# A change to a kernel

A Trainium2 kernel in raw Bass. Each change is traced through the code before it is run; then its result is given, and at the end why.

## The inputs

From the reference program:

~~~python
kernel_name = 'mk_decoder_preln_d1_seqx_r4_377f78'
~~~

The reference program's inputs, by name, type and shape:

~~~text
x: float32 [16, 128, 512]
ctx_1024: float32 [16, 128, 256]
fside_BxSx2_0: float32 [16, 128, 2]
L0_attn_Wq: float32 [512, 2048]
L0_attn_Wk: float32 [512, 2048]
L0_attn_Wv: float32 [512, 2048]
L0_attn_Wo: float32 [2048, 512]
L0_attn_bo: float32 [512]
L0_xattn_Wq: float32 [512, 512]
L0_xattn_Wkv: float32 [256, 1024]
L0_xattn_Wout: float32 [512, 512]
L0_xattn_bout: float32 [512]
L0_ffn_gate_up_packed: int32 [2816, 64]
L0_ffn_gate_up_scales: float16 [4, 2816]
L0_ffn_down_packed: int32 [512, 176]
L0_ffn_down_scales: float16 [11, 512]
~~~

## The kernel

This version passes the check below. Parts that the changes do not touch are left out, as marked.

~~~python
import math
from contextlib import ExitStack
import concourse.bass as bass
from concourse import mybir
F32 = mybir.dt.float32
F32R = mybir.dt.float32r
F16 = mybir.dt.float16
I32 = mybir.dt.int32
U32 = mybir.dt.uint32
BF16 = mybir.dt.bfloat16
ALU = mybir.AluOpType
ACT = mybir.ActivationFunctionType
# ... lines 13 to 17 left out
def done(n):
    return START + 1 + n
# ... lines 20 to 26 left out
class LayerNorm:
# ... lines 28 to 52 left out
        at = self.parts[i]
# ... lines 54 to 58 left out
        at = self.parts[i]
# ... lines 60 to 62 left out
    def factors(self, dve, i):
        at = self.parts[i]
        dve.wait_ge(self.rstd_done, i + 1)
        dve.scalar_tensor_tensor(self.shift[:, at], self.mean_var[:, at, 0], -1.0, self.rstd[:, at], ALU.mult,
                                 ALU.mult).then_inc(self.shift_done, 1)
    def normalise_first(self, dve):
        dve.wait_ge(self.rstd_done, 1)
        dve.tensor_scalar(self.normed[:, 0, :], self.x[:, 0, :], self.mean_var[:, 0, 0:1], self.rstd[:, 0:1], ALU.subtract,
                          ALU.mult).then_inc(self.norm_done, 1)
    def normalise(self, act, b):
        act.wait_ge(self.shift_done, self.part_of(b))
        if b >= 2:
            act.wait_ge(self.turned, b - 1)
        act.activation(self.normed[:, b % 2, :], self.x[:, b, :], ACT.Identity, bias=self.shift[:, b:b + 1],
                       scale=self.rstd[:, b:b + 1]).then_inc(self.norm_done, 1)
# ... lines 78 to 88 left out
        at = slice(None), slice(None), slice(b * P, (b + 1) * P)
# ... lines 90 to 92 left out
def linear_attention(nc, block, sems, even, raw, x, stats, ident, ones, minus_half, x_dram, Wq, Wk, Wv, Wo, bo,
                     normed, attention_after):
    D, INNER = Wq.shape
    KT = D // P
    NB = x.shape[1]
# ... lines 98 to 157 left out
    attention = attention_after(weights_ready, kv_done, y_done, y_added)
# ... lines 159 to 186 left out
    def _(pool):
# ... lines 188 to 205 left out
        def split_group(g, gg):
            pool.wait_ge(raw_in, g * 64)
            pool.wait_ge(y_done, done((g - 2) * NB + NB - 1))
            for n, (raw, w) in enumerate(split_parts[gg]):
                pool.tensor_tensor(w[0][:, :, :], raw, ones[:, :].unsqueeze(2).to_broadcast(list(raw.shape)), ALU.mult)\
# ... lines 211 to 221 left out
    def _(act):
# ... lines 223 to 229 left out
        ln.normalise(act, 1)
        first_high(1)
        ln.high(act, 1, ln_ps)
        ln.normalise(act, 2)
        act.wait_ge(first_q_in, 16)
        first_high(2)
        ln.normalise(act, 3)
# ... lines 237 to 255 left out
        def first_steps():
            for s in range(NB):
                turns = TURNS.get(s, ())
                if turns:
                    ln.normalise(act, turns[0])
# ... lines 261 to 265 left out
                if len(turns) > 1:
                    ln.high(act, turns[0], ln_ps)
                    ln.normalise(act, turns[1])
# ... lines 269 to 412 left out
    def _(dve):
# ... lines 414 to 446 left out
        def divide(n, p):
# ... lines 448 to 454 left out
            dve.tensor_tensor(o_rows[p][:, :, :], num_heads[:, :, 0:HD],
                              inv[p][:, :, :].to_broadcast([P, HG, HD]), ALU.mult).then_inc(o_scaled, 1)
# ... lines 457 to 509 left out
        attention.normalise(dve, 0)
# ... lines 511 to 515 left out
        attention.normalise(dve, 1)
# ... lines 517 to 519 left out
class CrossAttention:
    def __init__(self, nc, ctx, sems, even, raw, early, linear, x, stats, ident, ones, minus_half, ctx_dram, pos, Wq, Wkv,
# ... lines 522 to 530 left out
        self.KT, self.CT = D // P, Wkv.shape[0] // P
        self.NB = x.shape[1]
# ... lines 533 to 535 left out
        KT, CT, NB, H, HD, SLOT = self.KT, self.CT, self.NB, self.H, self.HD, self.SLOT
# ... lines 537 to 639 left out
        self.out_done = sem("out_done")
        self.added = sem("added")
        self.measured = sem("measured")
# ... lines 643 to 664 left out
    def turn_x(self, pe, m):
        pe.wait_ge(self.normed_done, done(m))
        pe.wait_ge(self.added, done(m - 4))
# ... lines 668 to 699 left out
    def turn_last_k(self, pe, j):
        m = self.NB - 1
        pe.wait_ge(self.k_lo, done(m))
        if j == 0:
            pe.wait_ge(self.q_copied, done(m))
            pe.wait_ge(self.added, done(m - 3))
# ... lines 706 to 761 left out
    def turn_attn(self, pe, n, projected):
# ... lines 763 to 765 left out
        else:
            pe.wait_ge(self.added, done(n - 1))
# ... lines 768 to 771 left out
    def project_out(self, pe, n, tiles):
# ... lines 773 to 777 left out
        if k == self.KT - 1:
            mm.then_inc(self.out_done, 1)
# ... lines 780 to 903 left out
    def attn_high(self, act, n):
        act.wait_ge(self.attn_turned, done(n))
        act.wait_ge(self.out_done, done(n - 1))
# ... lines 907 to 966 left out
    def normalise(self, dve, m):
        at = slice(m, m + 1) if isinstance(m, int) else bass.ds(m, 1)
        row = self.x[:, at, :].rearrange("p b d -> p (b d)")
        early = isinstance(m, int) and m < 4
        dve.wait_ge(self.rstd_done, 1 + m // 2 if early else 4)
        dve.wait_ge(self.x_turned, done(m - 1))
        dve.tensor_scalar(self.normed[:, :], row, self.mean_var[:, at, 0:1].rearrange("p b e -> p (b e)"),
                          self.rstd[:, at], ALU.subtract, ALU.mult).then_inc(self.normed_done, 1)
    def copy_tables(self, dve, m):
        at = slice(m, m + 1) if isinstance(m, int) else bass.ds(m, 1)
        dve.wait_ge(self.q_rotated, done(m - 1))
        if isinstance(m, int) and m == 0:
            dve.wait_ge(self.trig, 2)
            dve.tensor_scalar(self.sin[:, :, :, :, 0], self.sin[:, :, :, :, 1], -1.0, None, ALU.mult)\
# ... lines 981 to 1019 left out
    def scale_heads(self, dve, b, half):
# ... lines 1021 to 1025 left out
        dve.tensor_tensor(self.attn[:, heads * half:heads * (half + 1), :], self.out_heads[:, :, 0:self.HD],
                          self.inv_sum[:, :, :].to_broadcast([P, heads, self.HD]), ALU.mult).then_inc(self.scaled, 1)
# ... lines 1028 to 1031 left out
    def add_output(self, dve, n):
        at = slice(n, n + 1) if isinstance(n, int) else bass.ds(n, 1)
        row = self.x[:, at, :].rearrange("p b d -> p (b d)")
        dve.wait_ge(self.out_done, done(n))
        dve.wait_ge(self.biased, done(n))
        dve.tensor_tensor(row, row, self.ps_x[:, :], ALU.add).then_inc(self.added, 1)
    def measure_output(self, dve, n):
        at = slice(n, n + 1) if isinstance(n, int) else bass.ds(n, 1)
        row = self.x[:, at, :].rearrange("p b d -> p (b d)")
        dve.wait_ge(self.added, done(n))
        dve.bn_stats(self.stats[:, at, :].rearrange("p b s -> p (b s)"), row).then_inc(self.measured, 1)
# ... lines 1043 to 1046 left out
    def split_weights(self, pool):
        pool.wait_ge(self.linear_y_done, done(self.linear_steps - self.NB - 1))
        for n, w in enumerate((self.wq, self.wkv)):
            pool.wait_ge(self.w_in[n], 16)
            pool.tensor_tensor(w[0], self.raw[n], self.ones[:, :].unsqueeze(2).to_broadcast(list(self.raw[n].shape)),
                               ALU.mult).then_inc(self.w_hi, 1)
            pool.wait_ge(self.w_hi, n + 1)
            pool.tensor_tensor(w[1], self.raw[n], w[0].bitcast(F32), ALU.subtract).then_inc(self.w_lo, 1)
    def vector_step(self, dve, s, p):
# ... lines 1056 to 1058 left out
        if over:
            self.add_output(dve, n - 1)
# ... lines 1061 to 1075 left out
        if project:
            if not isinstance(s, int) or l + 1 < self.NB:
                self.normalise(dve, l + 1)
# ... lines 1079 to 1089 left out
    def rotate(self, pool, which, m):
# ... lines 1091 to 1100 left out
        pool.tensor_tensor(self.by_cos[:, :].rearrange("p (h e) -> p h e", h=self.H), rows, cos, ALU.mult)
        pool.tensor_tensor(self.by_sin[:, :].rearrange("p (h f e) -> p h f e", h=self.H, e=2), swapped, sin, ALU.mult)\
# ... lines 1103 to 1107 left out
    def rotate_first_q(self, dve):
# ... lines 1109 to 1116 left out
        dve.tensor_tensor(by_cos.rearrange("p (h e) -> p h e", h=self.H), rows, cos, ALU.mult)
        dve.tensor_tensor(by_sin.rearrange("p (h f e) -> p h f e", h=self.H, e=2), swapped, sin, ALU.mult)\
# ... lines 1119 to 1122 left out
        at = slice(m, m + 1) if isinstance(m, int) else bass.ds(m, 1)
# ... lines 1124 to 1127 left out
    def pool_step(self, pool, l):
        self.rotate(pool, "k", l)
        self.rotate(pool, "q", l)
        self.add_bias(pool, l)
    def run(self, block):
        NB, H, HD = self.NB, self.H, self.HD
# ... lines 1134 to 1170 left out
        def _(pool):
# ... lines 1172 to 1193 left out
            for l in range(1, 4):
                invert(l)
                self.pool_step(pool, l)
            with pool.Fori(2, NB // 2) as i:
                for p in range(2):
                    self.pool_step(pool, i * 2 + p)
# ... lines 1200 to 1280 left out
        self.logits_t(pe, a, 0, 1)
        self.weigh_values(pe, a, 0, 0)
        self.project_out(pe, z, (0,))
        self.turn_last_k(pe, 3)
        self.project_out(pe, z, (1,))
        ffn.turn_x(pe, 1)
        self.project_out(pe, z, (2, 3))
        self.logits(pe, b, 1, 3)
        self.logits_t(pe, a, 0, 2)
        self.weigh_values(pe, a, 0, 1)
        ffn.turn_x(pe, 2)
        self.turn_out(pe, a, 0)
        self.logits_t(pe, a, 0, 3)
        self.weigh_values(pe, a, 0, 2)
        self.turn_max(pe, b, False)
        ffn.turn_x(pe, 3)
        self.weigh_values(pe, a, 0, 3)
        ffn.turn_gate_up(pe, 0)
        self.turn_out(pe, a, 1)
        ffn.turn_down(pe, 0)
        self.logits_t(pe, b, 1, 0)
        ffn.start_step(pe, 0)
        ffn.group(pe, 0, 0)
        ffn.group(pe, 0, 1)
        self.turn_attn(pe, a, False)
        ffn.turn_gate_up(pe, 1)
        self.logits_t(pe, b, 1, 1)
        self.weigh_values(pe, b, 1, 0)
        ffn.group(pe, 0, 2)
        ffn.group(pe, 0, 3)
        self.project_out(pe, a, (0, 1))
        self.logits_t(pe, b, 1, 2)
        self.weigh_values(pe, b, 1, 1)
        self.project_out(pe, a, (2, 3))
        ffn.group(pe, 0, 4)
        self.turn_out(pe, b, 0)
        ffn.turn_down(pe, 1)
        ffn.group(pe, 0, 5)
        self.logits_t(pe, b, 1, 3)
        self.weigh_values(pe, b, 1, 2)
        ffn.group(pe, 0, 6)
        ffn.group(pe, 0, 7)
        self.weigh_values(pe, b, 1, 3)
        ffn.start_step(pe, 1)
        ffn.group(pe, 1, 0)
        ffn.group(pe, 1, 1)
        self.turn_out(pe, b, 1)
        ffn.turn_gate_up(pe, 2)
        for q in range(2, 5):
            ffn.group(pe, 1, q)
        self.turn_attn(pe, b, False)
        ffn.turn_down(pe, 2)
        for q in range(5, 8):
            ffn.group(pe, 1, q)
        self.project_out(pe, b, range(4))
    def scalar_tail(self, act, ffn):
        b = self.NB - 1
        a, z = b - 1, b - 2
        self.exponential(act, z, 2)
        self.copy_out(act, z, 0)
        self.copy_q_cols(act, b, 1, 0)
        self.copy_k_cols(act, b, 1, 0)
        ffn.copy_scales(act)
        self.exponential(act, z, 3)
        self.copy_max(act, a)
        self.copy_q_cols(act, b, 1, 1)
        self.copy_k_cols(act, b, 1, 1)
        ffn.x_high(act, 0)
        self.copy_out(act, z, 1)
        self.copy_q_cols(act, b, 1, 2)
        self.copy_k_cols(act, b, 1, 2)
        self.exponential(act, a, 0)
        self.copy_v(act, b, 1)
        self.attn_high(act, z)
        self.copy_q_cols(act, b, 1, 3)
        self.exponential(act, a, 1)
        self.copy_k_cols(act, b, 1, 3)
        ffn.x_high(act, 1)
        self.exponential(act, a, 2)
        self.copy_out(act, a, 0)
# ... lines 1361 to 1387 stand in the diff
        self.attn_high(act, b)
# ... lines 1389 to 1396 stand in the diff
        self.add_output(dve, z - 1)
        self.maxima(dve, a, 3)
        self.split_max(dve, a)
        self.measure_output(dve, z - 1)
        ffn.start_vector(dve)
        self.scale_heads(dve, z, 0)
        self.maxima(dve, b, 0)
        ffn.code(dve, 0)
        ffn.x_low(dve, 0)
        self.maxima(dve, b, 1)
        self.scale_heads(dve, z, 1)
        self.maxima(dve, b, 2)
        self.attn_low(dve, z)
        ffn.x_low(dve, 1)
        self.add_output(dve, z)
        self.maxima(dve, b, 3)
        self.split_max(dve, b)
        self.measure_output(dve, z)
        ffn.x_low(dve, 2)
        self.scale_heads(dve, a, 0)
        ffn.code(dve, 1)
        ffn.x_low(dve, 3)
        self.scale_heads(dve, a, 1)
        ffn.down_low(dve, 0)
        self.attn_low(dve, a)
        ffn.add_group(dve, 0, 2)
        ffn.add_group(dve, 0, 3)
        ffn.code(dve, 2)
        self.add_output(dve, a)
        ffn.add_group(dve, 0, 4)
        self.scale_heads(dve, b, 0)
        ffn.down_low(dve, 1)
        ffn.add_group(dve, 0, 5)
        self.measure_output(dve, a)
        ffn.add_group(dve, 0, 6)
        ffn.add_group(dve, 0, 7)
        self.scale_heads(dve, b, 1)
        for q in range(2, 5):
            ffn.add_group(dve, 1, q)
        self.attn_low(dve, b)
        ffn.add_group(dve, 1, 5)
# ... lines 1438 to 1445 stand in the diff
            ffn.ln.variances(dve, q)
        ffn.code(dve, 4)
    BATCHES = (0, 2, 4, 10, 16)
    def load_positions(self, sp):
        sp.dma_start(self.pos[:, :, :], self.pos_dram.rearrange("b t a -> t b a")).then_inc(self.pos_in, 16)
    def start_scalar(self, act):
        start(act, self.ctx_hi, self.x_hi, self.k_copied, self.v_copied, self.q_copied, self.q_cols_done,
              self.max_copied, self.exp_done, self.o_copied, self.attn_hi, self.k_cols_done)
    def start_vector(self, dve):
        start(dve, self.normed_done, self.tables_copied, self.ctx_lo, self.x_lo, self.k_hi, self.k_lo, self.q_hi, self.q_lo,
              self.maxed, self.max_hi, self.max_lo, self.inverted, self.scaled, self.attn_lo, self.added)
    def start_tensor(self, pe):
        start(pe, self.ctx_turned, self.x_turned, self.k_done, self.v_done, self.q_done, self.k_turned,
              self.q_turned, self.logits_done, self.max_turned, self.logits_t_done, self.values_done,
              self.attn_turned, self.out_done, self.o_turned)
    def variances(self, dve, i):
        first, last = self.BATCHES[i:i + 2]
        for b in range(first, last):
            dve.bn_stats(self.stats[:, b, :], self.x[:, b, :]).then_inc(self.stats_done, 1)
        dve.wait_ge(self.stats_done, last)
        for b in range(first, last):
            dve.bn_aggr(self.mean_var[:, b, :], self.stats[:, b, :]).then_inc(self.mean_done, 1)
        dve.wait_ge(self.mean_done, last)
        dve.tensor_scalar(self.var_eps[:, first:last], self.mean_var[:, first:last, 1], EPS_LN, None, ALU.add)\
            .then_inc(self.var_done, 1)
    def angles(self, dve):
        TWO_PI = 2 * math.pi
        dve.wait_ge(self.pos_in, 16)
        steps = [0]
        def stepped(ins):
            ins.then_inc(self.angle_step, 1)
            steps[0] += 1
            dve.wait_ge(self.angle_step, steps[0])
        for f in range(4):
            stepped(dve.tensor_scalar(self.angle[:, :, :, f], self.pos[:, :, :], 10000.0 ** (-f / 4), None, ALU.mult))
        ROUND = 1.5 * 2.0 ** 23
        stepped(dve.tensor_scalar(self.turns[:, :, :, :], self.angle[:, :, :, :], 1 / TWO_PI, ROUND, ALU.mult, ALU.add))
        stepped(dve.tensor_scalar(self.turns[:, :, :, :], self.turns[:, :, :, :], ROUND, None, ALU.subtract))
        high = 6.28125
        middle = math.floor((TWO_PI - high) * 2 ** 21) / 2 ** 21
        for part in (high, middle, TWO_PI - high - middle):
            stepped(dve.scalar_tensor_tensor(self.angle[:, :, :, :].rearrange("p b a f -> p (b a f)"),
                                             self.turns[:, :, :, :].rearrange("p b a f -> p (b a f)"), -part,
                                             self.angle[:, :, :, :].rearrange("p b a f -> p (b a f)"), ALU.mult, ALU.add))
        stepped(dve.tensor_scalar(self.angle[:, :, :, :], self.angle[:, :, :, :], 3.1415925, -3.1415925, ALU.min, ALU.max))
class FeedForward:
    GROUPS, SUMMED, BANKS = 8, 6, 4
    PLAIN, EARLY, LATE = (2, 1, 2, 1, 2, 1, 2, 1), (3, 3, 3, 3, 0, 0, 0, 0), (0, 0, 0, 0, 3, 3, 3, 3)
    def __init__(self, nc, ctx, sems, before, even, raw, normed, x, stats, ident, minus_half, gu_packed, gu_scales, down_packed, down_scales,
                 out):
        sb = lambda n, s, d: ctx.enter_context(nc.sbuf_tensor("c_" + n, s, d))
        ps = lambda n, s, d: ctx.enter_context(nc.psum_tensor("c_" + n, s, d))
        sem = lambda n: sems.enter_context(nc.semaphore("c_" + n))
        self.attention = before
        self.early = done(4 * x.shape[1] - 5)
        self.nc, self.x, self.ident, self.out = nc, x, ident, out
        self.gu_packed, self.gu_scales, self.down_packed, self.down_scales = gu_packed, gu_scales, down_packed, down_scales
        NB = self.NB = x.shape[1]
        D = self.D = x.shape[2]
        KT = self.KT = D // P
        C = self.C = gu_packed.shape[0] // 2 // P
        self.PASSES = NB // 4
        self.STEPS = self.PASSES * C
        self.WG, self.WD = D // 8, P // 8
        self.WORDS = 2 * self.WG + KT * self.WD
        self.acc = [sb(f"acc{i}", [P, 2, 512], F32) for i in range(2)]
        self.gu_s = sb("gu_s", [P, 2, C, KT], F32)
        self.down_s = sb("down_s", [P, KT, C], F32)
        self.ident16 = sb("ident16", [P, P], F16)
        self.ident_b = sb("ident_b", [P, P], BF16)
        self.packed = [sb(f"packed{i}", [P, self.WORDS], I32) for i in range(2)]
        self.down_rows = sb("down_rows", [P, KT, P], F32)
        self.ln = LayerNorm(sb, sem, "ln_", x, stats, None, ident, minus_half, normed)
        tiles = lambda t, at, n: t[:, at:at + n * P].rearrange("p (i o) -> p i o", o=P)
        self.w_gu = [tiles(even, 4096 + 1024 * c, 2 * KT) for c in range(2)] + \
            [sb("w_gu2", [P, 2 * KT, P], F32R)]
        self.w_down = [[tiles(even, 6144 + 1024 * c + 512 * i, KT) for i in range(2)] for c in range(2)] + \
            [[sb(f"w_down2{s}", [P, KT, P], F32R) for s in "hl"]]
        self.w_gu += [sb(f"w_gu{c}", [P, 2 * KT, P], F32R) for c in range(3, C)]
        self.w_down += [[sb(f"w_down{c}{s}", [P, KT, P], F32R) for s in "hl"] for c in range(3, C)]
# ... lines 1526 to 1528 left out
        self.gu_s16 = self.acc[0][0:KT, :, :].rearrange("p a n -> p (a n)").bitcast(F16)
        self.down_s16 = self.acc[1][0:C, 0, :].bitcast(F16)
        self.gu_s16_more = self.down_rows[0:KT, :, :].rearrange("p t i -> p (t i)").bitcast(F16)
        scratch = raw[:, 0:12 * self.WORDS].bitcast(U32).rearrange("p (i j w) -> p i j w", i=3, j=4)
        self.codes, self.sign = [scratch[:, i, :, :] for i in range(2)], scratch[:, 2, :, :]
        self.y_rows = scratch[:, :, :, :].rearrange("p i j w -> p (i j w)").bitcast(F32)[:, 0:4 * D]\
            .rearrange("p (t d) -> p t d", t=4)
        self.gu_rows = raw[:, 2304:2816].bitcast(BF16)
        self.squares = self.down_rows[:, :, :].rearrange("p t i -> p (t i)")
# ... lines 1538 to 1548 left out
        self.scales_copied = sem("scales_copied")
        self.bits_cut = sem("bits_cut")
        self.coded = sem("coded")
        self.gu_cast = sem("gu_cast")
        self.down_scaled = sem("down_scaled")
        self.gu_turned = sem("gu_turned")
        self.down_turned = sem("down_turned")
# ... lines 1556 to 1582 left out
                if q < 2:
                    self.add_slot(("group", n, q), self.first_copied, 2 * n + q + 1)
                else:
                    self.add_slot(("group", n, q), self.summed, self.SUMMED * n + q - 1)
                if q == 1 and self.decodes(n):
                    self.add_slot(("gu", c + 1), self.gu_ready, c + 2)
                if q == 4 and self.decodes(n):
                    self.add_slot(("down", c + 1), self.down_lo, c + 2)
            if self.batch_turned(n) is not None:
                b = self.batch_turned(n)
                self.add_slot(("x", b), self.ln.lo_done, b + 1)
    def add_slot(self, what, emptied, count, bank=None):
        self.bank[what] = len(self.slots) % self.BANKS if bank is None else bank
        self.slots.append((what, emptied, count))
    def decodes(self, n):
        return n + 1 < self.C
    def batch_turned(self, n):
        tb, c = divmod(n, self.C)
        return 4 * (tb + 1) + c - 3 if tb + 1 < self.PASSES and 3 <= c < 7 else None
    def psum(self, *what):
        return self.ps_g[:, self.bank[what], :]
    def wait_bank(self, pe, *what):
        at, bank = [w for w, _, _ in self.slots].index(what), self.bank[what]
        before = [i for i in range(at) if self.bank[self.slots[i][0]] == bank]
        if before:
            pe.wait_ge(self.slots[before[-1]][1], self.slots[before[-1]][2])
        elif bank == 3:
            pe.wait_ge(self.scales_copied, 2)
        elif bank == 0:
            pe.wait_ge(self.attention.max_copied, done(self.NB - 1))
        else:
            pe.wait_ge(self.attention.maxed, done(4 * self.NB - 1))
        if what == ("x", 1):
            pe.wait_ge(self.attention.v_copied, done(self.NB - 1))
    def wait_downs(self, engine, n):
        tb, c = divmod(n, self.C)
        if c == self.C - 1:
            engine.wait_ge(self.y_done, 4 * tb + 4)
        else:
            engine.wait_ge(self.down_done, tb * (self.C - 1) + c + 1)
    def first_loads(self, sp):
        sp.wait_ge(self.attention.k_turned, self.early)
        sp.wait_ge(self.attention.q_rotated, done(self.NB - 1))
        self.load_packed(sp, 0)
        sp.dma_start(self.gu_s16, self.gu_scales[:, 0:2048]).then_inc(self.scales_in, 16)
        sp.dma_start(self.gu_s16_more[:, 0:2 * self.C * P - 2048], self.gu_scales[:, 2048:2 * self.C * P])\
            .then_inc(self.scales_in, 16)
        sp.dma_start(self.down_s16[:, 0:self.D], self.down_scales).then_inc(self.scales_in, 16)
        self.load_packed(sp, 1)
    def load_packed(self, sp, c):
        p = c % 2
        if c >= 2:
            sp.wait_ge(self.bits_cut, c - 1)
        for a in range(2):
            src = self.gu_packed.rearrange("(a c p) w -> a c p w", a=2, p=P)[a, c]
            sp.dma_start(self.packed[p][:, a * self.WG:(a + 1) * self.WG], src).then_inc(self.packed_in[p], 16)
        src = self.down_packed.rearrange("(t p) (c w) -> c p t w", p=P, w=self.WD)[c]
        sp.dma_start(self.packed[p][:, 2 * self.WG:].rearrange("p (t w) -> p t w", w=self.WD), src)\
            .then_inc(self.packed_in[p], 16)
    def cut_bits(self, dve, c, j):
        p = c % 2
        if j == 0:
            dve.wait_ge(self.packed_in[p], 48 * (c // 2 + 1))
            if c >= 1:
                dve.wait_ge(self.coded, c)
            if c >= 2:
                dve.wait_ge(self.gu_cast, c - 1)
                dve.wait_ge(self.down_scaled, 4 * (c - 1))
        for into, left, mask in ((self.codes[p], 9 - 4 * j, 0x0E000E00), (self.sign, 12 - 4 * j, 0x80008000)):
            op = ALU.logical_shift_left if left >= 0 else ALU.logical_shift_right
            ins = dve.tensor_scalar(into[:, j, :], self.packed[p][:, :].bitcast(U32), abs(left), mask, op, ALU.bitwise_and)
        if j == 3:
            ins.then_inc(self.bits_cut, 1)
    def join_code(self, dve, c):
        dve.wait_ge(self.bits_cut, c + 1)
        dve.tensor_tensor(self.codes[c % 2], self.codes[c % 2], self.sign, ALU.bitwise_or).then_inc(self.coded, 1)
    def cast_gate_up(self, act, c):
        act.wait_ge(self.coded, c + 1)
        if c >= 1:
            act.wait_ge(self.gu_turned, c)
# ... lines 1663 to 1668 stand in the diff
            act.wait_ge(self.down_turned, c)
        for t in range(self.KT):
            at = 2 * self.WG + t * self.WD
            words = self.codes[c % 2][:, :, at:at + self.WD].bitcast(F16).rearrange("p j q -> p q j")
            act.activation(self.down_rows[:, t, :].rearrange("p (q j) -> p q j", j=4), words, ACT.Copy,
                           scale=self.down_s[:, t, c:c + 1]).then_inc(self.down_scaled, 1)
    def turn_gate_up(self, pe, c):
        self.wait_bank(pe, "gu", c)
        pe.wait_ge(self.gu_cast, c + 1)
        turned = self.psum("gu", c).bitcast(BF16)
        for i in range(2 * self.KT):
            mm = pe.transpose(turned[:, i * P:(i + 1) * P], self.gu_rows[:, i * P:(i + 1) * P], self.ident_b[:, :])
        mm.then_inc(self.gu_turned, 1)
    def place_gate_up(self, act, c):
        act.wait_ge(self.gu_turned, c + 1)
        act.activation(self.w_gu[c][:, :, :], self.psum("gu", c).bitcast(BF16).rearrange("p (i o) -> p i o", o=P),
                       ACT.Copy).then_inc(self.gu_ready, 1)
    def turn_down(self, pe, c):
        self.wait_bank(pe, "down", c)
        pe.wait_ge(self.down_scaled, 4 * (c + 1))
        for t in range(self.KT):
            mm = pe.transpose(self.psum("down", c)[:, t * P:(t + 1) * P], self.down_rows[:, t, :], self.ident[:, :])
        mm.then_inc(self.down_turned, 1)
    def down_high(self, act, c):
        act.wait_ge(self.down_turned, c + 1)
        act.activation(self.w_down[c][0][:, :, :], self.psum("down", c).rearrange("p (t h) -> p t h", h=P), ACT.Copy)\
            .then_inc(self.down_hi, 1)
    def down_low(self, dve, c):
        dve.wait_ge(self.down_hi, c + 1)
        dve.tensor_tensor(self.w_down[c][1][:, :, :], self.psum("down", c).rearrange("p (t h) -> p t h", h=P),
                          self.w_down[c][0][:, :, :].bitcast(F32), ALU.subtract).then_inc(self.down_lo, 1)
    def turn_scales(self, pe):
        pe.wait_ge(self.scales_in, 48)
        pe.wait_ge(self.ident16_made, 2)
        pe.wait_ge(self.attention.k_copied, done(self.NB - 1))
        pe.wait_ge(self.attention.v_copied, done(self.NB - 2))
        C, KT = self.C, self.KT
        for t in range(2 * C):
            src = self.gu_s16[:, t * P:(t + 1) * P] if t < 16 else self.gu_s16_more[:, (t - 16) * P:(t - 15) * P]
            pe.transpose(self.ps_g[:, 3, :].bitcast(F16)[:, t * KT:(t + 1) * KT], src, self.ident16[0:KT, 0:KT])
        for t in range(KT):
            mm = pe.transpose(self.ps_g[:, 3, :].bitcast(F16)[:, 128 + t * 16:128 + t * 16 + C],
                              self.down_s16[:, t * P:(t + 1) * P], self.ident16[0:C, 0:C])
        mm.then_inc(self.scales_turned, 1)
    def copy_scales(self, act):
        C, KT = self.C, self.KT
        act.wait_ge(self.scales_turned, 1)
        turned = self.ps_g[:, 3, :].bitcast(F16)
        act.activation(self.gu_s[:, :, :, :].rearrange("p a c g -> p (a c g)"), turned[:, 0:2 * C * KT], ACT.Copy)\
            .then_inc(self.scales_copied, 1)
        act.activation(self.down_s[:, :, :], turned[:, 128:128 + KT * 16].rearrange("p (t c) -> p t c", c=16)[:, :, 0:C],
                       ACT.Copy, scale=2.0 ** 14).then_inc(self.scales_copied, 1)
    def start_vector(self, dve):
        dve.wait_ge(self.attention.k_turned, self.early)
        dve.tensor_copy(self.ident_b[:, :], self.ident[:, :]).then_inc(self.ident_b_made, 1)
        self.ln.variances(dve, 0)
    def code(self, dve, c):
        for j in range(4):
            self.cut_bits(dve, c, j)
        self.join_code(dve, c)
    def normalise(self, engine, b):
        ln = self.ln
        engine.wait_ge(ln.rstd_done, b // 4 + 1)
        if b >= 2:
            engine.wait_ge(ln.turned, b - 1)
        engine.tensor_scalar(ln.normed[:, b % 2, :], self.x[:, b, :], ln.mean_var[:, b, 0:1], ln.rstd[:, b:b + 1],
                             ALU.subtract, ALU.mult).then_inc(ln.norm_done, 1)
    def x_psum(self, b):
        return self.psum("x", b).rearrange("p (k t) -> p k t", t=P)
    def turn_x(self, pe, b):
        pe.wait_ge(self.ln.norm_done, b + 1)
        self.wait_bank(pe, "x", b)
        for k in range(self.KT):
            mm = pe.transpose(self.x_psum(b)[:, k, :], self.ln.normed[:, b % 2, k * P:(k + 1) * P], self.ident[:, :])
        mm.then_inc(self.ln.turned, 1)
    def x_high(self, act, b):
        tb = b // 4
        act.wait_ge(self.ln.turned, b + 1)
        if tb >= 2:
            act.wait_ge(self.group_done, self.GROUPS * self.C * (tb - 1))
# ... lines 1749 to 1833 left out
    def add_group(self, dve, n, q):
# ... lines 1835 to 1841 left out
        dve.scalar_tensor_tensor(acc, self.psum("group", n, q), self.gu_s[:, a, n % self.C, k:k + 1], acc, ALU.mult,
                                 ALU.add).then_inc(self.summed, 1)
    def multiply(self, engine, n):
# ... lines 1845 to 1847 left out
        engine.tensor_tensor(acc[:, 1, :], acc[:, 0, :], acc[:, 1, :], ALU.mult).then_inc(self.h_made, 1)
# ... lines 1849 to 1864 left out
    def mean_squares(self, dve, at):
        dve.wait_ge(self.squared, at.stop)
        dve.tensor_scalar(self.mean_sq[:, at], self.sum_sq[:, at], 1.0 / self.D, EPS_RMS, ALU.mult, ALU.add)\
            .then_inc(self.mean_done, 1)
    def invert_rms(self, pool, i):
        at = self.PARTS[i]
        pool.wait_ge(self.mean_done, i + 1)
        pool.tensor_tensor(self.inv_rms[:, at], self.mean_sq[:, at],
                           self.minus_half[:, :].to_broadcast([P, at.stop - at.start]), ALU.pow).then_inc(self.rms_done, 1)
    def add_normed(self, dve, b):
        dve.wait_ge(self.rms_done, [b in range(p.start, p.stop) for p in self.PARTS].index(True) + 1)
        dve.scalar_tensor_tensor(self.x[:, b, :], self.y_tile(b), self.inv_rms[:, b:b + 1], self.x[:, b, :], ALU.mult,
                                 ALU.add).then_inc(self.out_made, 1)
    def scalar_step(self, act, n):
        tb, c = divmod(n, self.C)
        for a in range(2):
            self.first_group(act, n, a)
        if self.decodes(n):
            self.place_gate_up(act, c + 1)
        if n >= 1:
            self.silu(act, n - 1)
        if self.decodes(n):
            self.down_high(act, c + 1)
        if n >= 1:
            self.h_high(act, n - 1)
        if self.decodes(n + 1):
            self.cast_gate_up(act, c + 2)
            self.scale_down(act, c + 2)
        if tb >= 1 and c == 1:
            for t in range(4):
                self.copy_y(act, 4 * (tb - 1) + t)
        if tb >= 1 and 2 <= c < 6:
            self.square(act, 4 * (tb - 1) + c - 2)
        if self.batch_turned(n) is not None:
            self.x_high(act, self.batch_turned(n))
    def vector_step(self, dve, n):
        tb, c = divmod(n, self.C)
        decodes = self.decodes(n + 2)
        if n >= 1 and self.batch_turned(n - 1) is not None:
            self.x_low(dve, self.batch_turned(n - 1))
        self.add_group(dve, n, 2)
        self.add_group(dve, n, 3)
        if decodes:
            self.cut_bits(dve, c + 3, 0)
        self.add_group(dve, n, 4)
        if decodes:
            self.cut_bits(dve, c + 3, 1)
        self.add_group(dve, n, 5)
        if self.decodes(n):
            self.down_low(dve, c + 1)
        self.add_group(dve, n, 6)
        if decodes:
            self.cut_bits(dve, c + 3, 2)
        self.add_group(dve, n, 7)
        if decodes:
            self.cut_bits(dve, c + 3, 3)
            self.join_code(dve, c + 3)
        if tb >= 1 and c == 6:
            self.mean_squares(dve, self.PARTS[tb - 1])
        if tb >= 1 and 7 <= c < 11:
            self.add_normed(dve, 4 * (tb - 1) + c - 7)
    def pool_step(self, pool, n):
        tb, c = divmod(n, self.C)
        if tb + 1 < self.PASSES and 2 <= c < 6:
            self.normalise(pool, 4 * (tb + 1) + c - 2)
        if n >= 1:
            self.multiply(pool, n - 1)
            self.h_low(pool, n - 1)
        if tb >= 1 and c == 6:
            self.invert_rms(pool, tb - 1)
    def run(self, block):
        NB, C, KT, D, STEPS = self.NB, self.C, self.KT, self.D, self.STEPS
        SPLIT = 2 * self.D
        self.PARTS = [slice(b, b + 4) for b in range(0, NB - 4, 4)] + [slice(b, b + 1) for b in range(NB - 4, NB)]
        @block.sync
        def _(sp):
            for c in range(2, C):
                self.load_packed(sp, c)
            for i, at in enumerate(self.PARTS):
                sp.wait_ge(self.out_made, at.stop)
                sp.dma_start(self.out[at].rearrange("b t d -> t b d"), self.x[:, at, :]).then_inc(self.stored, 16)
            sp.wait_ge(self.stored, 16 * len(self.PARTS))
        @block.gpsimd
        def _(pool):
            pool.wait_ge(self.attention.k_turned, self.early)
            pool.memset(self.ident16[:, :], 0.0).then_inc(self.ident16_made, 1)
            pool.wait_ge(self.ident16_made, 1)
# ... lines 1952 to 1961 stand in the diff
                self.pool_step(pool, n)
            for i in range(self.PASSES - 1, len(self.PARTS)):
# ... lines 1964 to 1970 stand in the diff
            self.h_high(act, STEPS - 1)
            for b in range(NB - 4, NB):
# ... lines 1973 to 1979 stand in the diff
            self.last_downs(pe)
        @block.vector
        def _(dve):
            for n in range(2, STEPS):
                self.vector_step(dve, n)
            self.multiply(dve, STEPS - 1)
            dve.wait_ge(self.h_lo, STEPS - 1)
            self.h_low(dve, STEPS - 1)
            at = self.PASSES - 1
            self.mean_squares(dve, self.PARTS[at])
            for b in range(NB - 4, NB):
                if b + 1 < NB:
                    self.mean_squares(dve, self.PARTS[at + b + 5 - NB])
                self.add_normed(dve, b)
def decoder_layer(nc, x_in, ctx_in, pos_in, Wq, Wk, Wv, Wo, bo, xWq, xWkv, xWout, xbout,
                  gu_packed, gu_scales, down_packed, down_scales, out):
    NB, T, D = x_in.shape
    with ExitStack() as ctx:
        sb = lambda n, s, d: ctx.enter_context(nc.sbuf_tensor(n, s, d))
        x = sb("x", [P, NB, D], F32)
        ident = sb("ident", [P, P], F32)
        minus_half = sb("minus_half", [P, 1], F32)
        ones = sb("ones", [P, 1], F32)
        stats = sb("stats", [P, NB, 6], F32)
        const_set = ctx.enter_context(nc.semaphore("const_set"))
        with nc.Block() as block:
            @block.gpsimd
            def _(pool):
                pool.memset(minus_half[:, :], -0.5).then_inc(const_set, 1)
                pool.memset(ident[:, :], 0.0).then_inc(const_set, 1)
                pool.memset(ones[:, :], 1.0).then_inc(const_set, 1)
                pool.wait_ge(const_set, 3)
                pool.affine_select(out=ident[:, :], in_=ident[:, :], compare_op=ALU.not_equal, fill=1.0,
                                   base=0, pattern=[[-1, P]], channel_multiplier=1).then_inc(const_set, 1)
                pool.wait_ge(const_set, 4)
        even, raw = sb("even", [P, 8192], F32R), sb("raw", [P, 4096], F32)
        normed = sb("normed", [P, 2, D], F32)
        early = (sb("pos", [P, NB, 2], F32), sb("half_pi", [P, 1], F32), sb("angle", [P, NB, 2, 4], F32),
                 sb("turns", [P, NB, 2, 4], F32), sb("tables", [P, NB, 2, 2, 4, 2], F32),
                 [normed[:, i, 0:xWkv.shape[0]] for i in range(2)])
        scope = ExitStack()
        def attention_after(*linear):
            attention = CrossAttention(nc, scope, ctx, even, raw, early, linear, x, stats, ident, ones, minus_half, ctx_in,
                                       pos_in, xWq, xWkv, xWout, xbout)
            scope.close()
            attention.after = FeedForward(nc, scope, ctx, attention, even, raw, normed, x, stats, ident, minus_half, gu_packed,
                                          gu_scales, down_packed, down_scales, out)
            scope.close()
            return attention
        with nc.Block() as block:
            attention = linear_attention(nc, block, ctx, even, raw, x, stats, ident, ones, minus_half, x_in, Wq, Wk, Wv, Wo,
                                         bo, normed, attention_after)
            attention.run(block)
            attention.after.run(block)
_INS = ['x', 'ctx_1024', 'fside_BxSx2_0', 'L0_attn_Wq', 'L0_attn_Wk', 'L0_attn_Wv', 'L0_attn_Wo', 'L0_attn_bo',
        'L0_xattn_Wq', 'L0_xattn_Wkv', 'L0_xattn_Wout', 'L0_xattn_bout', 'L0_ffn_gate_up_packed',
        'L0_ffn_gate_up_scales', 'L0_ffn_down_packed', 'L0_ffn_down_scales']
def kernel(**inputs):
    import numpy as _np
    import concourse.bacc as _bacc
    from concourse import mybir as _mybir
    from concourse.bass_utils import run_bass_kernel_spmd as _run
    nc = _bacc.Bacc("TRN2", target_bir_lowering=False, num_devices=1)
    arrays, args = {}, []
    for name in _INS:
        a = _np.ascontiguousarray(inputs[name])
        arrays[f"in_{name}"] = a
        args.append(nc.dram_tensor(f"in_{name}", a.shape, _mybir.dt.from_np(a.dtype), kind="ExternalInput").ap())
    args.append(nc.dram_tensor("out_x", (16, 128, 512), _mybir.dt.float32, kind="ExternalOutput").ap())
    decoder_layer(nc, *args)
    r = _run(nc, [arrays], core_ids=[0])
    return r.results[0]["out_x"]
~~~

## The check

Each version is built for the chip and then run in the instruction-level simulator with its race detector on. The run must end, and the outputs must be finite and agree with the reference within bounds. A version can fail by a data race, a semaphore race, a deadlock, NaN or inf, wrong values, a read of memory that it has not written, or a refusal by the build. The simulator fills memory that was never written with NaN and refuses most reads of bytes that still belong to an earlier tile.

## Change 1, to the kernel above

~~~diff
--- before.py
+++ after.py
@@ -1361,27 +1361,21 @@
         ffn.x_high(act, 2)
         self.exponential(act, a, 3)
         self.copy_max(act, b)
-        ffn.cast_gate_up(act, 0)
         ffn.x_high(act, 3)
         self.copy_out(act, a, 1)
-        ffn.scale_down(act, 0)
         ffn.place_gate_up(act, 0)
         self.exponential(act, b, 0)
         ffn.down_high(act, 0)
         self.attn_high(act, a)
-        ffn.cast_gate_up(act, 1)
         for i in range(2):
             ffn.first_group(act, 0, i)
         self.exponential(act, b, 1)
-        ffn.scale_down(act, 1)
         ffn.place_gate_up(act, 1)
         self.exponential(act, b, 2)
         self.copy_out(act, b, 0)
         ffn.down_high(act, 1)
         self.exponential(act, b, 3)
-        ffn.cast_gate_up(act, 2)
         self.copy_out(act, b, 1)
-        ffn.scale_down(act, 2)
         for i in range(2):
             ffn.first_group(act, 1, i)
         ffn.place_gate_up(act, 2)
@@ -1389,8 +1383,6 @@
         ffn.silu(act, 0)
         ffn.down_high(act, 2)
         ffn.h_high(act, 0)
-        ffn.cast_gate_up(act, 3)
-        ffn.scale_down(act, 3)
     def vector_tail(self, dve, ffn):
         b = self.NB - 1
         a, z = b - 1, b - 2
@@ -1438,8 +1430,8 @@
         ffn.down_low(dve, 2)
         for q in range(6, 8):
             ffn.add_group(dve, 1, q)
+        self.add_output(dve, b)
         ffn.code(dve, 3)
-        self.add_output(dve, b)
         self.measure_output(dve, b)
         dve.wait_ge(self.measured, self.NB)
         for q in range(1, 4):
@@ -1663,6 +1655,23 @@
         words = self.codes[c % 2][:, :, 0:2 * self.WG].bitcast(F16).rearrange("p j q -> p q j")
         act.activation(self.gu_rows[:, :].rearrange("p (q j) -> p q j", j=4), words, ACT.Copy, scale=2.0 ** 14)\
             .then_inc(self.gu_cast, 1)
+    def cast_early(self, pool, c):
+        pool.wait_ge(self.coded, c + 1)
+        if c >= 1:
+            pool.wait_ge(self.gu_turned, c)
+        words = self.codes[c % 2][:, :, 0:2 * self.WG].bitcast(F16).rearrange("p j q -> p q j")
+        pool.tensor_scalar(self.gu_rows[:, :].rearrange("p (q j) -> p q j", j=4), words, 2.0 ** 14, None, ALU.mult)\
+            .then_inc(self.gu_cast, 1)
+    def scale_early(self, pool, c):
+        pool.wait_ge(self.coded, c + 1)
+        pool.wait_ge(self.scales_copied, 2)
+        if c >= 1:
+            pool.wait_ge(self.down_turned, c)
+        for t in range(self.KT):
+            at = 2 * self.WG + t * self.WD
+            words = self.codes[c % 2][:, :, at:at + self.WD].bitcast(F16).rearrange("p j q -> p q j")
+            pool.tensor_scalar(self.down_rows[:, t, :].rearrange("p (q j) -> p q j", j=4), words,
+                               self.down_s[:, t, c:c + 1], None, ALU.mult).then_inc(self.down_scaled, 1)
     def scale_down(self, act, c):
         act.wait_ge(self.coded, c + 1)
         if c >= 1:
@@ -1952,10 +1961,18 @@
             pool.affine_select(out=self.ident16[:, :], in_=self.ident16[:, :], compare_op=ALU.not_equal, fill=1.0, base=0,
                                pattern=[[-1, P]], channel_multiplier=1).then_inc(self.ident16_made, 1)
             self.ln.pool(pool, 0)
-            for b in range(4):
+            for b in range(2):
                 self.normalise(pool, b)
-            for n in range(2):
-                self.pool_step(pool, n)
+            self.cast_early(pool, 0)
+            self.scale_early(pool, 0)
+            for b in range(2, 4):
+                self.normalise(pool, b)
+            for c in range(1, 3):
+                self.cast_early(pool, c)
+                self.scale_early(pool, c)
+            self.pool_step(pool, 1)
+            self.cast_early(pool, 3)
+            self.scale_early(pool, 3)
             for q in range(1, 4):
                 self.ln.pool(pool, q)
             for n in range(2, STEPS):
@@ -1964,7 +1981,7 @@
                 self.invert_rms(pool, i)
         @block.scalar
         def _(act):
-            act.wait_ge(self.attention.measured, NB)
+            act.wait_ge(self.attention.out_done, done(NB - 1))
             for n in range(2, STEPS):
                 self.scalar_step(act, n)
             self.silu(act, STEPS - 1)
@@ -1973,7 +1990,7 @@
                 self.square(act, b)
         @block.tensor
         def _(pe):
-            pe.wait_ge(self.attention.measured, NB)
+            pe.wait_ge(self.attention.added, done(NB - 1))
             for n in range(2, STEPS):
                 self.tensor_step(pe, n)
             self.downs(pe, STEPS - 2, range(12))
~~~

### Trace

1. Hunks in order.
- `scalar_tail`: `cast_gate_up` and `scale_down` for c = 0 to 3 leave the Scalar queue (`gu_rows`, `down_rows`, `gu_cast`, `down_scaled`).
- `vector_tail`: `add_output(dve, b)` goes ahead of `code(dve, 3)` (`x`, `ps_x`, `added`).
- New `cast_early` and `scale_early` on GpSimd, with the same buffers and semaphores.
- Pool block: casts 0 to 3 are interleaved with `normalise` 0 to 3 and `pool_step(1)`; `pool_step(0)` is dropped.
- Scalar block: the wait on `measured` becomes `out_done`.
- Tensor block: the wait on `measured` becomes `added`.

2. Legality of the new operands. D = 512 gives WG = 64, KT = 4, WD = 16, WORDS = 128 + 64 = 192. `codes[p][:, :, 0:128]` as F16 is [P, 4, 256], read as (q, j) = 256 x 4; `gu_rows` is 512 words as BF16 = 1024 elements = 256 x 4. For `scale_early`, 16 words give 32 F16, so 32 x 4 = 128, which equals P. All operands are SBUF: `codes` and `gu_rows` lie in `raw`, and `down_rows` and `down_s` are `sb` tensors. The PSUM ban on GpSimd is not touched. Code scratch ends at 12 x 192 = 2304, where `gu_rows` starts, so an instruction does not overlap its own source. F16 subnormals (mask 0x0E00) enter the multiply; the Trainium skill does not say that GpSimd flushes them, and nothing printed does either.

3. Who writes the inputs first? `codes`: `join_code` increments `coded`, and both functions wait `coded, c + 1`. `down_s`: `copy_scales` makes the second `scales_copied` increment, and `scale_early` has `pool.wait_ge(self.scales_copied, 2)`. The old `scale_down` on Scalar had no such wait; on GpSimd the added wait is what gives this order. `down_rows` first holds `gu_s16_more`; its reader is `turn_scales`, whose `scales_turned` precedes `copy_scales`, so the same wait covers the overwrite.

4. Reuse. `cast_early(c)` waits `gu_turned, c` before overwriting `gu_rows`; `scale_early(c)` waits `down_turned, c`. On the source side, `cut_bits(2)` waits `gu_cast >= 1` and `down_scaled >= 4` before rewriting `codes[0]`; `cut_bits(3)` waits 2 and 8; `cut_bits(4)` waits 3 and 12; `cut_bits(5)` waits 4 and 16. Each count is reached by the Pool increments for c - 2.

5. Two engines now increment `gu_cast` and `down_scaled`. Can Scalar's first increment mix with Pool's? Scalar resumes at `scalar_step(2)`, which calls `cast_gate_up(act, 4)`; it waits `gu_turned, 4`, and `turn_gate_up(3)` waits `gu_cast, 4`, all four from Pool. Likewise `scale_down(4)` waits `down_turned, 4`, behind `down_scaled >= 16`. Every Pool increment is therefore known before Scalar's first.

6. Deadlock, early part. Pool: normalise 0 and 1, cast 0, scale 0. `coded` = 1 needs Vector through `scale_heads(z, 0)` and `maxima(b, 0)`; the printed tail has the last logits group of b before `turn_x(pe, 2)`, so no dependence on normalise 2 appears. Scale 0 needs `copy_scales`, early on Scalar. Normalise 2 needs `turned >= 1`, normalise 3 needs 2; Vector's `x_low(2)`, ahead of `code(1)`, then proceeds through `x_high(2)`.
Cast 1 needs `coded` 2 and `gu_turned` 1. `turn_gate_up(0)` comes after `turn_x(3)` and needs only cast 0. Scale 1 needs `turn_down(0)`, after `turn_out(a, 1)`; Scalar's `copy_out(a, 1)` now stands ahead of `place_gate_up(0)` with no cast wait between.

7. Deadlock, middle part. Cast 2 needs `code(2)`, which follows `down_low(0)` and groups (0,2), (0,3). Tensor runs `turn_gate_up(1)` first, needing cast 1, already before cast 2 on Pool. Scale 2 needs `turn_down(1)`, behind scale 1. Is cast 2 blocked by `pool_step(1)`? No: it precedes it. `pool_step(1)` runs `multiply(0)` and `h_low(0)`. Scalar reaches `silu(0)` after `place_gate_up(2)` (cast 2) and reaches `h_high(0)` after `down_high(2)` (scale 2); both were issued by Pool earlier. `pool_step(0)` did nothing: c = 0 is outside 2 to 5 and n is 0.

8. Deadlock, end. Vector's moved `add_output(b)` waits `project_out(b)`, the last Tensor tail item. Before it Tensor needs `turn_down(2)` (scale 2), and groups (1,5) to (1,7), whose banks are emptied by earlier `add_group` calls. Vector's `down_low(2)` and groups (1,6), (1,7) stand ahead of `add_output`. Nothing in that chain needs `coded` 4. Then `code(3)` runs, releasing cast 3, and `turn_gate_up(3)` in the later loop follows. The Pool `ln.pool(1..3)` calls come after scale 3, which needs only `turn_down(2)`. No cycle is found.

9. Scalar's weaker start. FeedForward tensors in `scope` can reuse attention space. Could `place_gate_up(3)` overwrite something live? After the final `out_done`, attention matmuls are complete: the skill's Tensor engine page says matmuls start and complete in program order. `project_out(b)` depends on the attention rows split by Vector and Scalar. Remaining attention work is `add_output` and `measure_output`, on `x`, `stats` and `ps_x`; `x` and `stats` are allocated outside `scope`. Pool's `add_bias(b)` lies on Pool's queue ahead of the casts, and `gu_turned` carries that to Scalar.

10. Tensor's weaker start. New PSUM accumulators may cover `ps_x`. Its last reader is `add_output(b)`, and `added` is attached to that very read, so bank access is ordered. What the former wait added, the `bn_stats` pass, reads SBUF `x` and touches no PSUM. `normalise` of later batches still waits `rstd_done` through `variances`, so the earlier start does not expose unnormalised rows.

11. Waits lost with Scalar's casts: `coded`, `gu_turned`, `down_turned`. `place_gate_up(c)` still waits `gu_turned, c + 1`, which implies `gu_cast` and `coded`; `down_high(c)` has the analogous chain. `x_high(3)` and `copy_out(a, 1)` lose an incidental `coded` 1; `copy_out`'s and `x_high`'s buffer waits are partly left out.

12. Could Pool's earlier cast 0 hit attention data in `raw[:, 2304:2816]`? Formerly Scalar reached it only after `exponential(a, 3)` and `copy_max(b)`; now `coded` 1 suffices, possibly before `turn_last_k(3)`. Printed users of `raw` are `split_group` and `split_weights` (both Pool, earlier on its own queue) and the scratch. Attention's other uses of `raw` are left out, so this point rests unproven, with no printed conflict.

13. Weighing: semaphores, counts and order hold on the printed lines. The riskiest new access is Pool's early write of `gu_rows` and `down_rows`; `pool.wait_ge(self.coded, c + 1)` and `pool.wait_ge(self.scales_copied, 2)` close its printed side. A pass is forecast, with a data race through a hidden alias as the main alternative.

Verdict before the run: it passes the check (chance of passing: 77 in 100).

### Result

The version passed the check.

## Why change 1 passed

A near version deadlocked:

~~~text
DeadlockException: Deadlock detected!
simulate(): machine quiescent with 9 timeline(s) still parked — deadlock:
  Core 0: PE waits for PL, PL waits for PE.
  The program has branches, so an instruction said to be still to come may never run.
  Core 0: PE is stuck at I-8795 (EventSemaphore, just before kernel.py:1751): c_ln_norm_done (Sem216) is 3 and must be >= 4. PL I-9134 (TensorScalarPtr, kernel.py:1743) would add 1, but comes 7 instructions after I-9124, where PL is stuck; 12 more instructions would add to it.
[cut]
~~~

From that version to this one:

~~~diff
--- before.py
+++ after.py
@@ -1964,10 +1964,11 @@
             for b in range(2):
                 self.normalise(pool, b)
-            for c in range(2):
+            self.cast_early(pool, 0)
+            self.scale_early(pool, 0)
+            for b in range(2, 4):
+                self.normalise(pool, b)
+            for c in range(1, 3):
                 self.cast_early(pool, c)
                 self.scale_early(pool, c)
-                self.normalise(pool, c + 2)
-            self.cast_early(pool, 2)
-            self.scale_early(pool, 2)
             self.pool_step(pool, 1)
             self.cast_early(pool, 3)
~~~

The change could most easily have broken at the place of `normalise(pool, 3)` in GpSimd's in-order stream. The Tensor tail issues `ffn.turn_x(pe, 3)` before `ffn.turn_gate_up(pe, 0)`, and `turn_x` waits `norm_done` at b + 1 = 4. `cast_early(pool, 1)` waits `gu_turned` at 1, which only `turn_gate_up(0)` supplies. So normalise 3 must precede cast 1 on Pool. The line `for b in range(2, 4):` puts normalise 2 and 3 there, after `scale_early(pool, 0)`.

The near version instead ran cast 0, scale 0, normalise 2, cast 1, scale 1, normalise 3. Its message has PE parked with `c_ln_norm_done` at 3, needing 4, and PL parked ahead of the instruction that would add 1; the 12 further adders fit batches 4 to 15. The message does not name Pool's semaphore. The code makes it likely the `gu_turned` wait of cast 1: `coded` 2 can be reached without `turn_x(3)`, and scale 1 comes only after cast 1.

Cast 0 has no such wait (`if c >= 1:`), and its `coded` 1 comes ahead of anything needing `turn_x(2)` on Vector. The deciding rule comes from the code: each queue's order joined with its waits must form no cycle. The message confirms it.

The trace in hindsight. The forecast was right. Step 6 decided it: normalise 3 before cast 1, with `turn_gate_up(0)` behind `turn_x(3)`. Two phrases are false. Step 6, "needs only cast 0": `turn_gate_up` also calls `wait_bank(pe, "gu", c)`, whose slot table is partly left out. Step 8, "which needs only turn_down(2)": scale 3 also waits `coded` 4 and `scales_copied` 2. `code(3)` supplies the former before the later `variances`, so no cycle follows. The final step names the writes to `gu_rows` and `down_rows` as riskiest; the near run shows queue position was the sharper risk. Steps 11 and 12 rested on left-out lines; the pass shows no race there in the simulator and settles nothing about a chip.

To carry over. When work that waits on another engine is moved onto an in-order queue, check for each such wait whether the engine that must satisfy it first waits on something standing later in the same queue.
